# A change to a kernel

A Trainium2 kernel in raw Bass. Each change is traced through the code before it is run; then its result is given, and at the end why.

## The inputs

The reference program's inputs, by name, type and shape:

~~~text
x: float32 [4, 1024, 256]
ctx_768: float32 [4, 64, 192]
L0_xattn_Wq1: float32 [256, 1024]
L0_xattn_Wk1: float32 [256, 1024]
L0_xattn_Wv1: float32 [256, 1024]
L0_xattn_Wo1: float32 [1024, 256]
L0_xattn_bo1: float32 [256]
L0_xattn_Wq2: float32 [256, 1024]
L0_xattn_Wk2: float32 [192, 1024]
L0_xattn_Wv2: float32 [192, 1024]
L0_xattn_Wo2: float32 [1024, 256]
L0_xattn_bo2: float32 [256]
L0_xattn_Wp: float32 [256, 2048]
L0_xattn_bp: float32 [2048]
L0_xattn_W2: float32 [1024, 256]
L0_xattn_b2: float32 [256]
L0_xattn_g1: float32 [256]
L0_xattn_be1: float32 [256]
L0_xattn_g2: float32 [256]
L0_xattn_be2: float32 [256]
L0_xattn_g3: float32 [256]
L0_xattn_be3: float32 [256]
~~~

## The kernel

This version passes the check below. Parts that the changes do not touch are left out, as marked.

~~~python
from collections import namedtuple
from contextlib import ExitStack
import concourse.bass as bass
from concourse import mybir
from concourse.alu_op_type import AluOpType as ALU
F32 = mybir.dt.float32
F32R = mybir.dt.float32r
ACT = mybir.ActivationFunctionType
AX = mybir.AxisListType
PART = 128
BANK = 512
EPS = 1e-5
SEMAPHORES = """
    x_first_loaded x_loaded0 x_loaded1 cols1_loaded cols_loaded ctx_loaded wkv2_loaded0 wkv2_loaded1 wkv2_loaded2 wkv2_loaded3 rests_loaded0 rests_loaded1 rests_loaded2 rests_loaded3 wqk_loaded wv_loaded wq2_loaded wo2_loaded
    wo1_loaded rows_loaded bp_loaded keys2_stored values2_stored keys2_loaded values2_loaded wp_loaded w2_loaded
    xf_loaded0 xf_loaded1 xf_loaded2 xf_loaded3 x1_stored x2_stored y_stored
# ... lines 17 to 25 stand in the diff
class Waits:
    def __init__(self, engine):
        self.engine, self.seen = engine, {}
    def wait_ge(self, semaphore, value):
        if self.seen.get(semaphore.name, 0) < value:
            self.engine.wait_ge(semaphore, value)
            self.seen[semaphore.name] = value
def numbered(keys):
    return {key: i + 1 for i, key in enumerate(keys)}
def block_kernel(nc, x, ctx, Wq1, Wk1, Wv1, Wo1, bo1, Wq2, Wk2, Wv2, Wo2, bo2, Wp, bp, W2, b2,
                 g1, be1, g2, be2, g3, be3, out):
    B, N, DIM = x.shape
    M, CD = ctx.shape[1:]
    INNER = Wq1.shape[1]
    DH = 64
    HEADS = INNER // DH
    HB = HEADS // 2
    HA = HEADS // 4
    SCALE = DH ** -0.5
    FF = W2.shape[0]
    KT = DIM // PART
    PAIRS = HEADS // 2
    TILES = N // PART
    CHUNKS = N // BANK
    TPC = BANK // PART
# ... lines 51 to 57 left out
    PRING = PAIRS + 1
# ... lines 59 to 61 left out
    TERMS = ((0, 0), (0, 1), (1, 0))
    FIRST = ((0, 0),)
    stack = ExitStack()
    with stack:
        def sb(name, shape, dt=F32):
            return stack.enter_context(nc.sbuf_tensor(name, shape, dt))
        def ps(name, shape):
            return stack.enter_context(nc.psum_tensor(name, shape, F32))
        def overlay(*specs):
            with ExitStack() as scope:
                return [scope.enter_context(nc.sbuf_tensor(n, [PART, *shape], dt)) for n, shape, dt in specs]
        ident = sb("ident", [PART, PART])
        eps = sb("eps", [PART, 1])
        fetched = sb("fetched", [PART, B + 2])
        cols = sb("cols", [PART, 6, KT])
        bp_col = sb("bp_col", [PART, 2 * FT])
        rows = sb("rows", [PART, 3, DIM])
# ... lines 79 to 85 stand in the diff
        sd = sb("sd", [PART, NT])
        rs1 = sb("rs1", [PART, TILES])
        rs2 = sb("rs2", [PART, NT])
        rs3 = sb("rs3", [PART, NT])
        negmean = sb("negmean", [PART, TILES])
        nmax = sb("nmax", [PART, 2, TPC, CHUNKS])
        pick = sb("pick", [PART, PART], F32R)
# ... lines 93 to 120 stand in the diff
        _, wo1_last, oT_last_hi, _, oT_last_lo = overlay(
            ("before_vT", [(PRING + TILES) * N], F32), ("wo1_last", [2, PAIRS, DIM], F32R),
            ("oT_last_hi", [PAIRS, PART], F32R), ("acc_between", [N], F32), ("oT_last_lo", [PAIRS, PART], F32R))
        wo1_hi = wv[:, :, :, :].rearrange("p w k n -> p (w k n)")
        _, wo1_in = overlay(
            ("kept_all", [(PRING + TILES) * N + TILES * BANK + (2 * ARING + 5) * BANK + 8 * N + PART
                          + 10 * KT * PART + 3 * KT * BANK], F32), ("wo1_in", [PAIRS, DIM], F32))
        _, wo1_made = overlay(("oT_first", [PRING - 2, N], F32), ("wo1_made", [PAIRS, DIM], F32R))
        (wkv2, wkv2_rest, _, wq2, wq2T, _, keys2, kv2, wo2, ctx_sb, ctxT) = overlay(
# ... lines 130 to 134 left out
            ("oT_last", [N], F32),
# ... lines 136 to 140 left out
        (values2,) = overlay(("values2", [B // 2, PAIRS, 2, DIM], F32))
        QF = 2 * FF // 4
        (wp0, wp1, wp2, wp3, _, crossB, valuesB_lo, turned_lo0, turned_lo1, w2, _, turned_lo2, _, valuesA, valuesA_lo, _,
         crossA, probs0, probs1, probs2, nmax2, lsum2, rsum2, _, turned0, turned1, turned2, valuesB) = overlay(
            *((f"wp{q}", [2, KT, 2, QF // 2], F32R) for q in range(4)),
            ("oT_rest", [N], F32),
# ... lines 147 to 163 left out
        (wp0_in, wp1_in, wp2_in, wp3_in, _, w2_in) = overlay(
            *((f"wp{q}_in", [2, KT, 2, QF // 2], F32) for q in range(4)), ("before_w2", [9 * N], F32),
            ("w2_in", [2, FT, DIM], F32))
# ... lines 167 to 170 left out
        (_, uT0, _, uT1, _, gate, _, u_full) = overlay(
            ("wp_kept", [9 * N], F32),
            ("uT0", [2, FT, BANK], F32R),
            ("w2_kept", [7 * N], F32),
            ("uT1", [2, FT, BANK], F32R),
            ("crossA_kept", [N], F32),
# ... lines 177 to 184 left out
        banks = {"S0a": SC[0][:, 0:BANK], "S0b": SC[0][:, BANK:], "S1a": SC[1][:, 0:BANK],
                 "S1b": SC[1][:, BANK:], "T0": FS[:, 0:BANK], "T1": FS[:, BANK:], "PV": PX[:, 0:BANK], "PJ": PX[:, BANK:]}
# ... lines 187 to 190 left out
        x1_dram = nc.dram_tensor("x_middle1", (B - 1, PART, TILES, DIM), F32, kind="Internal").ap()
        x2_dram = nc.dram_tensor("x_middle2", (NCH // 2, PART, TPC, DIM), F32, kind="Internal").ap()
# ... lines 193 to 204 left out
        rows_of_a, rows_of_v = numbered(ROWS_A), numbered(key for key in TURNS if key not in ROWS_A)
        def full_by_a(key, k):
            return key[0] == 1 and key[1] < CHUNKS or k == 0 and (key not in ROWS_A or key[1] % 2)
        full_a = numbered((key, k) for key in TURNS for k in range(KT) if full_by_a(key, k))
        full_v = numbered((key, k) for key in TURNS for k in range(KT) if not full_by_a(key, k))
        stat_of = numbered(
# ... lines 211 to 214 left out
            + [key for i in range(NT + 3) for key in
               [(3, i - 3)] * (i >= 3) + [(2, TILES * (B - 1) + i)] * (i < TILES)])
        root_of = numbered([(1, 0), (1, B)] + [(1, b) for b in range(1, B)] + [(2, 0), (2, B - 1), (2, B), (3, 0), (3, 1)])
        root2 = {cc: root_of[(2, 0) if ORDER[cc // CHUNKS] < B - 1 else (2, B - 1 + cc % CHUNKS)] for cc in range(NCH)}
        bias_of = numbered([(1, t) for t in range(NT)] + [(2, i) for i in range(NT)])
# ... lines 220 to 225 stand in the diff
        def turned_by(key, k=KT - 1):
            return KT * turn_of[key] + k + 1
        def xf_loads(n):
            return n // 4 + (1 if n % 4 < CHUNKS else 0) - (1 if n >= NCH else 0)
        def weights_of(P):
            c = (P % PAIRS) * PART
            return slice(c, c + PART)
        CTX_BANKS = ("S0a", "S0b", "S1a", "S1b", "PV", "PJ")
        TURN_BANKS = ("T0", "T1", "PV", "PJ")
        WQ2_BANKS = ("PV", "PJ", "S1a", "S1b")
        def fold_banks(n):
            return CTX_BANKS[2 * n % 6], CTX_BANKS[2 * n % 6 + 1]
        PASS_BANKS = (("T0", "T1"), ("PV", "PJ"))
# ... lines 239 to 244 left out
        def slot(C):
            P, c = divmod(C, CHUNKS)
            (b, n), D = divmod(C, BC), C // (4 * CHUNKS)
            jobs, between = [], []
            if n - BC + 4 in range(CHUNKS if b + 1 < B else 1):
                between += [("ln", next_norm(b, n - BC + 4), k) for k in range(KT)]
            if C % (4 * CHUNKS) == 4 * CHUNKS - 1 and D + 1 < GROUPS:
# ... lines 252 to 262 stand in the diff
        def out1_tiles(C):
            b, n = divmod(C, BC)
            return [(b - 1, TPC * (n - 1) + t) for t in range(TPC)] if b and n in (1, 2) else []
        def ring_pieces(b):
            first = PAIRS * b % PRING
            m = min(PAIRS, PRING - first)
            return [(slice(first, first + m), slice(0, m))] + [(slice(0, PAIRS - m), slice(m, PAIRS))] * (m < PAIRS)
# ... lines 270 to 279 left out
        def _(e):
            need = Waits(e)
            free = dict.fromkeys(banks, ((s.const, 0),))
# ... lines 283 to 286 left out
            def turn_half(key, k, bank):
                need.wait_ge(*rows_there(key))
                need.wait_ge(s.const, 3)
# ... lines 290 to 294 left out
                free[bank] = ((s.hT_lo, turned_by(key, k)),)
            def turn_norm(key, through=("T0", "T1")):
                for k, bank in enumerate(through):
                    turn_half(key, k, bank)
            def normed(key):
                need.wait_ge(s.hT_hi, turned_by(key))
                need.wait_ge(s.hT_lo, turned_by(key))
# ... lines 302 to 308 stand in the diff
                        bank = TURN_BANKS[2 * a + k]
                        need.wait_ge(s.ctx_loaded, 16)
                        need.wait_ge(s.const, 3)
                        bank_free(bank)
                        e.transpose(banks[bank][0:rows_k, 0:PART], ctx_sb[:, a, k * PART:k * PART + rows_k],
                                    ident[:, :]).then_inc(s.ctx_turned, 1)
                        free[bank] = ((s.ctx_copied, 2 * a + k + 1),) + (((s.ctx_copied_a, a + 1),) if k else ())
            def context_products(g):
                need.wait_ge(s.ctx_copied, 4)
# ... lines 318 to 324 left out
                need.wait_ge(s.ctx_copied_a, 2)
                need.wait_ge(rests_loaded[g], 32)
                for n in range(4 * g, 4 * g + 4):
                    i, p = CTX_ORDER[n]
                    bank = CTX_BANKS[n % 6]
                    r = slice(n % 2 * CREST, (n % 2 + 1) * CREST)
# ... lines 331 to 333 left out
                    free[bank] = ((s.kv2_a, n + 1),)
# ... lines 335 to 346 left out
            def fold_keys(p):
                need.wait_ge(s.wq2T_in, KT)
                need.wait_ge(s.wq2T_in_v, KT if p >= 4 else 0)
                need.wait_ge(s.kv2_a, ctx_of[0, p])
# ... lines 351 to 357 left out
                for semaphore, bank in zip((s.keys2_v, s.keys2_a), fold_banks(p)):
                    free[bank] = ((semaphore, p + 1),)
            def fold_values(n):
# ... lines 361 to 363 left out
                for o in range(2):
                    p = 2 * half + o
                    need.wait_ge(s.kv2_a, ctx_of[1, p])
# ... lines 367 to 371 left out
                for head, bank in enumerate(fold_banks(n % 2)):
                    free[bank] = ((s.values2_a, 2 * n + head + 1),)
            def project_qk(P, u, bank="PJ"):
                kind, c = (1 if u < 2 else 0), u % 2
# ... lines 376 to 378 left out
                for i, (w, h) in enumerate(TERMS):
                    for k in range(KT):
                        last = e.matmul(banks[bank], wqk[:, P % 2, w, kind, k, :],
# ... lines 382 to 384 left out
                free[bank] = ((s.split_lo, qk_of[P, u]),)
            def project_v(D, jt, bank="PJ"):
# ... lines 387 to 389 left out
                for i, (h, w) in enumerate(TERMS):
                    for k in range(KT):
                        last = e.matmul(banks[bank], hT[:, h, k, jt * PART:(jt + 1) * PART], wv[:, w, k, :],
                                        start=(i == k == 0), stop=(i == 2 and k == KT - 1))
                last.then_inc(s.v_projected, 1)
                free[bank] = ((s.v_copied, TILES * D + jt + 1),)
            def first_score(C, t, half, head):
                P, c = C // CHUNKS, C % CHUNKS
                bank = PASS_BANKS[head][half]
                need.wait_ge(s.split_hi, qk_of[P, 2 + c])
                need.wait_ge(s.split_hi, qk_of[P, half])
# ... lines 401 to 408 stand in the diff
            def score(R, part, head):
# ... lines 410 to 415 stand in the diff
                        need.wait_ge(s.split_lo, qk_of[P, u])
# ... lines 417 to 428 stand in the diff
                D, p = C // (4 * CHUNKS), C // CHUNKS % 4
                need.wait_ge(s.v_copied, TILES * D + jt + 1)
                need.wait_ge(s.exponential, R + 1)
                bank = products_bank(C)
                if jt == 0:
                    bank_free(bank)
                for head in range(2):
                    c0 = p * PART + head * DH
                    last = e.matmul(banks[bank][head * DH:(head + 1) * DH, :], vT[:, v_slot(D, jt), c0:c0 + DH],
                                    pT[:, jt, head, :], start=(jt == 0), stop=(jt == TILES - 1))
                last.then_inc(s.attended, 1)
                if jt == TILES - 1:
                    free[bank] = ((s.oT_written, C + 1),)
# ... lines 442 to 448 left out
            def out1_whole(b, t, bank):
# ... lines 450 to 452 left out
                for p in range(PAIRS):
                    last = e.matmul(banks[bank][:, 0:DIM], oT[:, (PAIRS * b + p) % PRING, t * PART:(t + 1) * PART],
# ... lines 455 to 576 left out
            for p in range(PAIRS):
                if p == 5:
                    turn_half((1, 1), 1, "T1")
# ... lines 580 to 586 left out
            for i in range(TILES):
                project_v(0, i, ("S0a", "S0b", "S1a", "S1b")[i % 4])
            project_qk(0, 3, "PJ")
            project_qk(1, 0, "S1a")
            project_qk(1, 2, "S1b")
            for C in range(NC):
# ... lines 593 to 599 stand in the diff
                        for head in range(2):
                            first_score(*next_part(C + 1, jt), head)
                for jt in range(TILES):
                    attend(TILES * C + jt)
                whole_array(slot(C))
            for i in range(NT + 3):
# ... lines 606 to 619 left out
                elif i < TILES:
# ... lines 621 to 629 left out
                    if f == 5 and c + 1 < NCH:
                        turn_norm((3, c + 1))
                    if c and f % 2 == 1:
                        ffn_down(c - 1, f // 2)
        @block.vector
# ... lines 635 to 642 stand in the diff
            def stats1(b, t):
                if b == 0 and t < TPC:
                    need.wait_ge(s.x_first_loaded, 16)
                else:
                    need.wait_ge(x_loaded[b % 2], 16 * (b // 2 + 1))
                ln_stats(xres[:, b % 2, t, :], mv1[:, t, :], (1, TILES * b + t))
            def ln_inverse(rs, root):
                need.wait_ge(s.ln_root, root_of[root])
                e.reciprocal(rs, sd[:, 0:rs.shape[-1]]).then_inc(s.ln_rstd, 1)
            def negate_means(mv, b):
                need.wait_ge(s.ln_turned, KT * CHUNKS * b)
                e.tensor_scalar(negmean[:, :], mv, -1.0, None, ALU.mult).then_inc(s.ln_negated, 1)
            def ln_rows(key, root, src, mv, rs, slots=range(TPC)):
                need.wait_ge(s.ln_rstd, root)
                need.wait_ge(s.ln_turned, KT * turn_of[key])
                for j in slots:
                    e.tensor_scalar(xn[:, j, :], src(j), mv[:, j, 0:1], rs[:, j:j + 1],
                                    ALU.subtract, ALU.mult).then_inc(s.ln_rows, 1)
            def norm1(i):
                t0 = i * TPC
                ln_rows((1, i), root_of[1, B * i], lambda j: xres[:, 0, t0 + j, :], mv1[:, t0:t0 + TPC], rs1[:, t0:t0 + TPC])
            def norm2(i, slots):
                t0 = TILES * ORDER[i // CHUNKS] + TPC * (i % CHUNKS)
                need.wait_ge(xf_loaded[i % 4], 16 * xf_loads(i))
                ln_rows((2, i), root2[i], lambda j: xf[:, i % 4, j, :], mv2[:, t0:t0 + TPC], rs2[:, t0:t0 + TPC], slots)
            def norm3(i, slots=range(TPC)):
                t0 = TPC * FORDER[i]
                need.wait_ge(xf_loaded[i % 4], 16 * xf_loads(NCH + i))
                ln_rows((3, i), root_of[3, int(t0 >= NT - TILES)], lambda j: xf[:, i % 4, j, :], mv3[:, t0:t0 + TPC],
                        rs3[:, t0:t0 + TPC], slots)
            def turn_half(key, k, bank):
                hi, lo = (hT[:, w, k, key[1] % 2 * BANK:(key[1] % 2 + 1) * BANK] for w in range(2))
                need.wait_ge(s.hT_hi, turned_by(key, k))
                if (key, k) in full_v:
                    need.wait_ge(s.cols_loaded, 64)
                    which = key[0] - 1
                    e.tensor_scalar(banks[bank], banks[bank], cols[:, 2 * which, k:k + 1],
                                    cols[:, 2 * which + 1, k:k + 1], ALU.mult, ALU.add).then_inc(s.hT_full_v, 1)
                    need.wait_ge(s.hT_full_v, full_v[key, k])
                else:
                    need.wait_ge(s.hT_full, full_a[key, k])
                e.tensor_tensor(lo, banks[bank], hi.bitcast(F32), ALU.subtract).then_inc(s.hT_lo, 1)
            def turn_norm(key, through=("T0", "T1")):
                for k, bank in enumerate(through):
                    turn_half(key, k, bank)
            def context_turn():
                bpt = PART // M
                for a in range(2):
                    for k, rows_k in ((0, PART), (1, CREST)):
                        need.wait_ge(s.ctx_turned, 2 * a + k + 1)
                        e.tensor_copy(ctxT[0:rows_k, k, a * bpt:(a + 1) * bpt, :],
                                      banks[TURN_BANKS[2 * a + k]][0:rows_k, 0:PART].rearrange("p (b m) -> p b m", b=bpt)
                                      ).then_inc(s.ctx_copied, 1)
            def fold_keys(p):
                need.wait_ge(s.keys2_product, p + 1)
                need.wait_ge(s.ctx_product, 2 * PAIRS)
                e.tensor_scalar(keys2[:, :, :, p * PART:p * PART + DH],
                                banks[fold_banks(p)[0]].rearrange("p (k b m) -> p b k m", k=KT, b=B), SCALE, None, ALU.mult
                                ).then_inc(s.keys2_v, 1)
            def turn_wq2():
                for k in range(KT):
# ... lines 704 to 716 stand in the diff
                e.tensor_reduce(nmax[:, head, t, half:half + 1], banks[PASS_BANKS[head][half]], AX.X, ALU.max,
                                negate=True).then_inc(s.row_max, 1)
            def gather_max(C):
                need.wait_ge(s.row_max, passed(C, TPC - 1, CHUNKS - 1, 1))
                need.wait_ge(s.max_turned, C)
                need.wait_ge(s.maxima_zeroed, 1)
                e.tensor_reduce(maxima[:, :, 0:TPC], nmax[:, :, :, :], AX.X, ALU.min).then_inc(s.max_in, 1)
            def turn_max(C):
                need.wait_ge(s.max_in, C + 1)
                need.wait_ge(s.const, 8)
                need.wait_ge(s.shift_in, C)
                for head in range(2):
                    for q in range(0, PART, SQUARE):
                        last = e.transpose(maxima_T[head * DH:head * DH + SQUARE, q:q + SQUARE],
                                           maxima[q:q + SQUARE, head, :])
                last.then_inc(s.max_turned, 1)
            def fold_sums(C):
                need.wait_ge(s.probs_added, (TILES - 1) * (C + 1))
                need.wait_ge(s.summed, C)
                e.tensor_reduce(folded[:, :], acc[:, C % ARING].rearrange("p h (b n) -> p (h b) n", n=SQUARE), AX.X, ALU.add,
                                apply_transpose=True).then_inc(s.acc_folded, 1)
            def invert_sums(C, bank):
                need.wait_ge(s.summed, C + 1)
                for head in range(2):
                    r = slice(head * DH, (head + 1) * DH)
# ... lines 742 to 747 left out
            def split_wo1(q):
                hi, lo = (w[:, 2 * q:2 * q + 2, :] for w in (wo1_made, wo1))
                need.wait_ge(s.wo1_made_a, q + 1)
                e.tensor_tensor(lo, wo1_in[:, 2 * q:2 * q + 2, :], hi.bitcast(F32), ALU.subtract).then_inc(s.wo1_lo, 1)
# ... lines 752 to 768 left out
            def split_keys(k, half):
                hi, lo = (keys_hl[0][:, w, k, half * BANK:(half + 1) * BANK] for w in range(2))
# ... lines 771 to 781 left out
            def exponential2(i):
# ... lines 783 to 794 left out
                need.wait_ge(s.shift_in, NC)
                e.tensor_tensor(P3[:, HB:], s3[:, HB:], nm[:, HB:].unsqueeze(2).to_broadcast([PART, HB, M]), ALU.add
                                ).then_inc(s.soft_sub, 1)
            def turn2(i):
# ... lines 799 to 801 left out
                for half in range(2):
                    hi, lo = (part[:, 4 * half:4 * half + 4, :].rearrange("p j n -> p (j n)") for part in turned[i % 3])
                    need.wait_ge(s.p2T_a, 2 * i + half + 1)
                    e.tensor_tensor(lo, banks[f"T{half}"], hi.bitcast(F32), ALU.subtract).then_inc(s.p2T_v, 1)
# ... lines 806 to 813 left out
            def ffn_up(c, f):
# ... lines 815 to 819 left out
                e.scalar_tensor_tensor(u_full[:, i % 3, :], banks[("S0b", "S1b")[f % 2]], bp_col[:, f:f + 1],
                                       gate[:, i % 4, :], ALU.add, ALU.mult).then_inc(s.gated, 1)
# ... lines 822 to 824 left out
                e.tensor_tensor(uT[c % 2][:, 1, f, :], u_full[:, i % 3, :], uT[c % 2][:, 0, f, :].bitcast(F32),
                                ALU.subtract).then_inc(s.u_lo, 1)
# ... lines 827 to 928 left out
        def _(e):
            need = Waits(e)
            def ln_root(var, root, stat):
                need.wait_ge(s.ln_agg, stat_of[stat])
                need.wait_ge(s.const, 4)
                need.wait_ge(s.ln_rstd, root_of[root] - 1)
                e.activation(sd[:, 0:var.shape[-1]], var, ACT.Sqrt, bias=eps[:, 0:1]).then_inc(s.ln_root, 1)
            def norm_rows(key, src, rs, t0):
                need.wait_ge(s.ln_negated, key[1] // CHUNKS if key[0] == 1 else B)
                need.wait_ge(s.ln_rstd, root_of[key[0], key[1] // CHUNKS])
                need.wait_ge(s.ln_turned, KT * turn_of[key])
                n = TPC * (rows_of_a[key] - 1)
                for j in range(TPC):
                    e.activation(xn[:, j, :], src(j), ACT.Identity, bias=negmean[:, t0 + j:t0 + j + 1]
                                 ).then_inc(s.ln_centred, 1)
                for j in range(TPC):
                    need.wait_ge(s.ln_centred, n + j + 1)
                    e.activation(xn[:, j, :], xn[:, j, :], ACT.Copy, scale=rs[:, t0 + j:t0 + j + 1]
                                 ).then_inc(s.ln_rows_a, 1)
# ... lines 948 to 954 left out
            def hT_free(key):
                norm, i = key
                if norm == 1 and i >= CHUNKS:
                    b = i // CHUNKS
                    need.wait_ge(s.qk_projected, qk_of[PAIRS * b - 1, 2 + i % CHUNKS])
                    need.wait_ge(s.v_projected, GROUPS_B * TILES * b)
                elif norm == 2 and i < CHUNKS:
                    need.wait_ge(s.qk_projected, qk_of[PAIRS * B - 1, 2 + i])
# ... lines 963 to 969 left out
            def turn_half(key, k, bank):
# ... lines 971 to 976 left out
                e.activation(hT[:, 0, k, c * BANK:(c + 1) * BANK], banks[bank], ACT.Identity, bias=b, scale=g
                             ).then_inc(s.hT_hi, 1)
                if (key, k) in full_a:
                    need.wait_ge(s.hT_hi, turned_by(key, k))
                    e.activation(banks[bank], banks[bank], ACT.Identity, bias=b, scale=g).then_inc(s.hT_full, 1)
# ... lines 982 to 984 left out
            def context_turn():
                bpt = PART // M
                for a in range(2):
                    need.wait_ge(s.ctx_copied, 2 * a + 2)
                    e.copy(ctxT[CREST:PART, 1, a * bpt:(a + 1) * bpt, :],
                           banks[TURN_BANKS[2 * a + 1]][0:CREST, 0:PART].rearrange("p (b m) -> p b m", b=bpt)
                           ).then_inc(s.ctx_copied_a, 1)
            def context_product(n):
                i, p = CTX_ORDER[n]
                need.wait_ge(s.ctx_product, n + 1)
                e.copy(kv2[:, i, p, :], banks[CTX_BANKS[n % 6]][:, 0:B * M]).then_inc(s.kv2_a, 1)
            def turn_wq2():
                for k in range(KT):
                    need.wait_ge(s.wq2_turned, 2 * k + 1)
                    e.copy(wq2T[:, 0:4, k * PART:(k + 1) * PART],
                           banks[WQ2_BANKS[2 * k]].rearrange("p (j n) -> p j n", j=4)).then_inc(s.wq2T_in, 1)
            def fold_keys(p):
                need.wait_ge(s.keys2_product, p + 1)
                need.wait_ge(s.ctx_product, 2 * PAIRS)
                e.activation(keys2[:, :, :, p * PART + DH:(p + 1) * PART],
                             banks[fold_banks(p)[1]].rearrange("p (k b m) -> p b k m", k=KT, b=B), ACT.Copy, scale=SCALE
                             ).then_inc(s.keys2_a, 1)
            def fold_values(n):
                half, b2 = divmod(n, B // 2)
                need.wait_ge(s.values2_product, n + 1)
                need.wait_ge(s.keys2_product, PAIRS)
                for head, bank in enumerate(fold_banks(n % 2)):
# ... lines 1012 to 1023 stand in the diff
                need.wait_ge(s.values2_product, PAIRS // 2 * (B // 2))
                if D:
                    need.wait_ge(s.attended, (4 * CHUNKS * D - 1) * TILES + jt + 1)
                e.copy(vT[:, v_slot(D, jt), :], banks[bank]).then_inc(s.v_copied, 1)
            def exponential(R):
                jt = R % TILES
                need.wait_ge(s.scored, 2 * R + 2)
# ... lines 1031 to 1034 left out
                e.activation(pT[:, jt].rearrange("p h n -> p (h n)"), SC[R % 2][:, :], ACT.Exp
                             ).then_inc(s.exponential, 1)
            def make_shift(C):
                need.wait_ge(s.max_turned, C + 1)
                need.wait_ge(s.mask_made, 1)
                need.wait_ge(s.scored, 2 * TILES * C)
                for t in range(TPC):
                    last = e.activation(shift[:, t * PART:(t + 1) * PART], maxima_T[:, :], ACT.Copy,
                                        scale=mask[:, t:t + 1])
                last.then_inc(s.shift_in, 1)
            def write_oT(C):
# ... lines 1046 to 1053 left out
                e.copy(oT[:, P % PRING, c * BANK:(c + 1) * BANK], banks[products_bank(C)]).then_inc(s.oT_written, 1)
            def split_wo1(q):
                need.wait_ge(s.wo1_loaded, 16)
                need.wait_ge(s.values2_stored, 16)
                e.copy(wo1_made[:, 2 * q:2 * q + 2, :], wo1_in[:, 2 * q:2 * q + 2, :]).then_inc(s.wo1_made_a, 1)
# ... lines 1059 to 1085 left out
            def split_keys(j, k):
                hi, lo = (keys_hl[j % 2][:, w, k, :] for w in range(2))
                need.wait_ge(s.keys2_loaded, 16 * (j + 1))
                e.copy(hi, lo.bitcast(F32)).then_inc(s.keys2_hi, 1)
            def split_values(j, half):
                hi, lo = (part[:, 4 * half:4 * half + 4, :] for part in values[j % 2])
# ... lines 1092 to 1094 left out
                e.copy(hi, lo.bitcast(F32)).then_inc(s.values2_hi, 1)
            def exponential2(i):
# ... lines 1097 to 1101 left out
                need.wait_ge(s.scored, 2 * ROUNDS)
                need.wait_ge(s.shift_in, NC)
# ... lines 1104 to 1116 left out
            def ffn_up(c, f):
# ... lines 1118 to 1126 left out
                e.copy(uT[c % 2][:, 0, f, :], u_full[:, i % 3, :]).then_inc(s.u_hi, 1)
            def fetch_table(function, n):
                need.wait_ge(s.const, 4)
# ... lines 1130 to 1213 left out
        def _(e):
            need = Waits(e)
            def split_weights(raw, hi, lo, semaphore, n):
                e.tensor_scalar(hi, raw, 1.0, 1.0, ALU.mult, ALU.mult).then_inc(semaphore, 1)
                need.wait_ge(semaphore, 2 * n + 1)
                e.tensor_tensor(lo, raw, hi.bitcast(F32), ALU.subtract).then_inc(semaphore, 1)
# ... lines 1220 to 1249 left out
            def add_probs(R):
                C, jt = R // TILES, R % TILES
                total = acc[:, C % ARING]
                need.wait_ge(s.exponential, R + 1)
                if jt == 1:
                    need.wait_ge(s.acc_folded, C - ARING + 1 if C >= ARING else 0)
                    e.tensor_tensor(total, pT[:, jt - 1], pT[:, jt], ALU.add).then_inc(s.probs_added, 1)
                else:
                    need.wait_ge(s.probs_added, (TILES - 1) * C + jt - 1)
                    e.tensor_tensor(total, total, pT[:, jt], ALU.add).then_inc(s.probs_added, 1)
            def scale_oT(C):
                there = oT[:, C // CHUNKS % PRING, C % CHUNKS * BANK:(C % CHUNKS + 1) * BANK]
                need.wait_ge(s.sum_inverse, C + 1)
                need.wait_ge(s.oT_written, C + 1)
                e.tensor_tensor(there, there, sums[:, C % 2, :], ALU.mult).then_inc(s.oT_scaled, 1)
            def split_oT(C, b, t):
                j = t % TPC
                hi, lo = oT_parts[t % 2]
# ... lines 1268 to 1277 left out
            def split_last(t):
# ... lines 1279 to 1282 left out
                for there, pairs in ring_pieces(b):
                    last = e.tensor_tensor(oT_last_lo[:, pairs, :], oT[:, there, t * PART:(t + 1) * PART],
                                           oT_last_hi[:, pairs, :].bitcast(F32), ALU.subtract)
                last.then_inc(s.oT_lo, 1)
            def scale2(i):
                P3 = probs[i % 3][:, :].rearrange("p (h m) -> p h m", h=HEADS)
                need.wait_ge(s.soft_inverse, i + 1)
                e.tensor_tensor(P3, P3, rsum2[:, i % 2, :].unsqueeze(2).to_broadcast([PART, HEADS, M]), ALU.mult
                                ).then_inc(s.scaled2, 1)
            def split_keys(j, k, half):
                hi, lo = (keys_hl[j % 2][:, w, k, half * BANK:(half + 1) * BANK] for w in range(2))
                need.wait_ge(s.keys2_hi, KT * j + k + 1)
                last = e.tensor_tensor(lo, lo.bitcast(F32), hi.bitcast(F32), ALU.subtract)
                if half:
                    last.then_inc(s.keys2_lo, 1)
            def split_values(j, half):
                hi, lo = (part[:, 4 * half:4 * half + 4, :] for part in values[j % 2])
                need.wait_ge(s.values2_hi, 2 * j + half + 1)
                e.tensor_tensor(lo, lo.bitcast(F32), hi.bitcast(F32), ALU.subtract).then_inc(s.values2_lo, 1)
            def split_ffn(n):
                q, f4 = n // 2, FT // 4
                need.wait_ge(s.wp_loaded, 16 * 8)
                need.wait_ge(s.w2_loaded, 16)
                if n % 2:
                    part = slice(q * f4, (q + 1) * f4)
                    split_weights(w2_in[:, 1, part], w2[:, 0, part], w2[:, 1, part], s.ffn_split, n)
# ... lines 1309 to 1315 stand in the diff
                            pattern=[[-1, PART]], channel_multiplier=1).then_inc(s.const, 1)
            e.memset(eps[:, :], EPS).then_inc(s.const, 1)
            e.memset(maxima_T[:, :], 0.0).then_inc(s.const, 1)
            e.memset(pick[:, :].bitcast(F32), 0.0).then_inc(s.const, 1)
            need.wait_ge(s.const, 6)
            for r in (0, DH):
                e.memset(pick[r:r + TPC, :].bitcast(F32), 1.0).then_inc(s.const, 1)
            need.wait_ge(s.const, 8)
            e.tensor_tensor(mask[:, :], ident[:, 0:TPC], ident[:, DH:DH + TPC], ALU.add).then_inc(s.mask_made, 1)
# ... lines 1325 to 1334 left out
            need.wait_ge(s.const, 8)
# ... lines 1336 to 1341 left out
            for C in range(NC):
                (P, c), (b, n) = divmod(C, CHUNKS), divmod(C, BC)
# ... lines 1344 to 1379 left out
        def _(e):
# ... lines 1381 to 1418 left out
            for i, w in enumerate((Wk2, Wv2)):
                for half in range(2):
                    part = slice(half * INNER // 2, (half + 1) * INNER // 2)
                    rest = slice(half * INNER // 4, (half + 1) * INNER // 4)
                    e.dma_start(wkv2[:, i, part], w[0:PART, part]).then_inc(wkv2_loaded[2 * i + half], 16)
# ... lines 1424 to 1445 left out
            need.wait_ge(s.keys2_a, PAIRS)
            need.wait_ge(s.keys2_v, PAIRS)
            e.dma_start(keys2_dram, keys2[:, :, :, :].rearrange("p b k n -> p b (k n)")).then_inc(s.keys2_stored, 16)
            need.wait_ge(s.values2_a, PAIRS * (B // 2))
            e.dma_start(values2_dram, values2[:, :, :, :, :]).then_inc(s.values2_stored, 16)
            load_x(1)
            for P in range(B * PAIRS):
# ... lines 1453 to 1469 left out
                if P % PAIRS == 1 and b:
# ... lines 1471 to 1473 left out
                    need.wait_ge(s.ln_agg, stat_of[2, TILES * b - 1])
# ... lines 1475 to 1481 left out
            need.wait_ge(s.scored, 2 * ROUNDS - 4 * TILES)
            load_keys2(0)
            need.wait_ge(s.scored, 2 * ROUNDS)
            need.wait_ge(s.shift_in, NC)
# ... lines 1486 to 1500 left out
            for i in range(NCH // 2):
# ... lines 1502 to 1510 left out
                need.wait_ge(s.ln_agg, stat_of[3, TPC * (i + 1) - 1])
                load_x1(i + NCH // 2)
            for i in range(NCH):
                b, t0 = ORDER[FORDER[i] // CHUNKS], FORDER[i] % CHUNKS * TPC
                pieces = [slice(0, TPC)] if i + 1 < NCH else [slice(j, j + 1) for j in range(TPC)]
                for part in pieces:
                    need.wait_ge(s.y_added, TPC * i + part.stop)
                    e.dma_start(out[b, (t0 + part.start) * PART:(t0 + part.stop) * PART, :].rearrange(
                        "(t p) d -> p t d", p=PART), xf[:, i % 4, part]).then_inc(s.y_stored, 16)
# ... lines 1520 to 1545 left out
~~~

## The check

Each version is built for the chip and then run in the instruction-level simulator with its race detector on. The run must end, and the outputs must be finite and agree with the reference within bounds. A version can fail by a data race, a semaphore race, a deadlock, NaN or inf, wrong values, a read of memory that it has not written, or a refusal by the build. The simulator fills memory that was never written with NaN and refuses most reads of bytes that still belong to an earlier tile. The race detector takes semaphore waits and drains, with what follows from them, as order. Queue order serves between TensorE's matmuls and transposes, except in the row-tile case below; on another engine it does not order a compute instruction's write after an earlier compute instruction's read, whatever the distance. It also counts as data races, when nothing orders them, two engines on one PSUM bank and 32-partition quadrant, reads included; two matmuls from different row tiles of one tiling mode into one bank and quadrant; and two Pool instructions in which different Q7 cores both read or both write the same 16 partitions, the cores being counted from each operand's start partition. A wait on an engine's compute instruction covers its earlier compute instructions. Most reads of SBUF or PSUM bytes last written under another tensor's name are refused, padding included.

## Change 1, to the kernel above

~~~diff
--- before.py
+++ after.py
@@ -17,9 +17,9 @@
     const mask_made quads_made maxima_zeroed wqk_split wv_split ffn_split probs_added bias_added bias3_added scaled2 keys2_lo
     ctx_turned ctx_product wq2_turned keys2_product values2_product ln_turned qk_projected v_projected first_scored0 first_scored1
     scored attended acc_folded summed out1_product scored2 turned2 out2_product up_product down_product
-    ctx_copied wq2T_in_v keys2_v ln_stats ln_agg ln_rstd ln_rows ln_negated hT_full_v hT_lo split_lo row_max max_in max_turned
+    ctx_copied wq2T_in_v keys2_v ln_stats ln_agg ln_rstd ln_rows ln_negated hT_full_v hT_lo keys_changed split_lo row_max max_in max_turned
     sum_inverted sum_inverse oT_scaled oT_hi oT_lo wo1_made_a wo1_lo wo1_stored wo1_lo_stored wo1_hi wo1_again wo1_last x1_added x2_added soft_max soft_sub soft_sum soft_inverse p2T_v gated u_lo y_added
-    ln_root ln_centred ln_rows_a hT_hi hT_full ctx_copied_a kv2_a wq2T_in keys2_a values2_a split_hi v_copied shift_in exponential oT_written
+    ln_root ln_centred ln_rows_a hT_hi hT_full ctx_copied_a kv2_a wq2T_in keys2_a values2_a keys_rounded keys_copied split_hi v_copied shift_in exponential oT_written
     keys2_hi keys2_lo_v exp2_first exp2 p2T_a gelu u_hi values2_hi values2_lo
 """
 Semaphores = namedtuple("Semaphores", SEMAPHORES.split())
@@ -79,7 +79,7 @@
         xres = sb("xres", [PART, 2, TILES, DIM])
         hT = sb("hT", [PART, 2, KT, N], F32R)
         xn = sb("xn", [PART, TPC, DIM])
-        stats = sb("stats", [PART, TILES, 6])
+        stats = sb("stats", [PART, TPC, 6])
         mv1 = sb("mv1", [PART, TILES, 2])
         mv2 = sb("mv2", [PART, NT, 2])
         mv3 = sb("mv3", [PART, NT, 2])
@@ -93,28 +93,34 @@
         mask = sb("mask", [PART, TPC])
         SQUARE = 32
         maxima = sb("maxima", [PART, 2, SQUARE])
-        ones = sb("ones", [PART, DH])
+        keys_full = sb("keys_full", [PART, BANK // 2])
         QB = BANK // SQUARE
         quads = sb("quads", [PART, PART])
         folded = sb("folded", [PART, 2 * QB])
         rsum = sb("rsum", [PART, QB])
-        (oT, pT, vT, acc, _, qk1, sums, qk0, shift, maxima_T, raw_qk, wqk, raw_v, wv, wo1) = overlay(
+        (oT, pT, vT, acc, shift, qk1, sums, qk0, maxima_T, raw_qk, wqk, raw_v, wv, wo1) = overlay(
             ("oT", [PRING, N], F32),
             ("pT", [TILES, 2, BANK], F32),
             ("vT", [TILES, BANK], F32),
             ("acc", [ARING, 2, BANK], F32),
-            ("acc_rest_kept", [2, BANK], F32),
-            ("qk1", [4, N], F32R),
+            ("shift", [BANK], F32R),
+            ("qk1", [4 * N + BANK], F32R),
             ("sums", [2, BANK], F32),
-            ("qk0", [4, N], F32R),
-            ("shift", [BANK], F32R),
+            ("qk0", [4 * N + BANK], F32R),
             ("maxima_T", [PART], F32),
             ("raw_qk", [2, KT, PART], F32),
             ("wqk", [2, 2, 2, KT, PART], F32R),
             ("raw_v", [KT, BANK], F32),
             ("wv", [2, KT, BANK], F32R),
             ("wo1", [PAIRS, DIM], F32R))
-        qk = (qk0, qk1)
+        PAIR = BANK // 2
+        queries1 = [tile[:, 0:2 * N].rearrange("p (w n) -> p w n", w=2) for tile in (qk0, qk1)]
+        keys_lo = [tile[:, 2 * N:3 * N].rearrange("p (c n) -> p c n", c=CHUNKS) for tile in (qk0, qk1)]
+        keys_hi = [tile[:, 3 * N:].rearrange("p (c n) -> p c n", c=CHUNKS) for tile in (qk0, qk1)]
+        def key_part(P, w, r, jt):
+            c, t = divmod(jt, TPC)
+            start = t * PART if w else (t + 2) % TPC * PART
+            return (keys_lo if w else keys_hi)[P % 2][r, c, start:start + PART]
         _, *places = overlay(("oT_kept", [PRING, N], F32),
                              *((f"oT_part{n}", [PAIRS, PART], F32R) for n in range(4)))
         oT_parts = (places[0:2], places[2:4])
@@ -220,6 +226,7 @@
         CTX_ORDER = [(i, TPC * half + p) for i in range(2) for half in range(PAIRS // TPC) for p in (0, 2, 1, 3)]
         ctx_of = numbered(CTX_ORDER)
         qk_of = numbered((P, u) for P in range(B * PAIRS) for u in (0, 2, 1, 3))
+        keys_of = numbered((P, u) for P in range(B * PAIRS) for u in range(CHUNKS))
         def rows_there(key):
             return ((s.ln_rows_a, TPC * rows_of_a[key]) if key in rows_of_a
                     else (s.ln_rows, TPC * rows_of_v[key]))
@@ -252,11 +259,11 @@
                 between += [("v", D + 1, jt) for jt in range(TILES)]
             through = ("PV", "T0") if between and between[0][0] == "ln" else ("PV", "S0b", "S1a")
             if 1 <= C < NC - 1:
-                jobs += [("sum", C - 1, "T1")]
+                jobs += [("sum", C - 1, "S1b")]
             jobs += [(*job, through[i % len(through)]) for i, job in enumerate(between)]
             after = P + 1 + c
             if after < B * PAIRS:
-                jobs += [("qk", after, 1 - c, "S1b")]
+                jobs += [("qk", after, 1 - c, "T1")]
             if after < B * PAIRS:
                 jobs += [("qk", after, 3 - c, "PJ")]
             return jobs + [("out1", *tile, through[i % len(through)]) for i, tile in enumerate(out1_tiles(C))]
@@ -302,7 +309,7 @@
             def rouse(n):
                 need.wait_ge(s.const, 1)
                 for _ in range(n):
-                    e.matmul(banks["S1b"][0:DH, 0:DH], ones[:, :], ones[:, :], start=True, stop=True)
+                    e.matmul(banks["S1b"][0:DH, 0:DH], sums[:, 0, 0:DH], sums[:, 0, 0:DH], start=True, stop=True)
             def context_turn():
                 for a in range(2):
                     for k, rows_k in ((0, PART), (1, CREST)):
@@ -401,8 +408,7 @@
                 bank_free(bank)
                 q0, r = c * BANK + t * PART, slice(head * DH, (head + 1) * DH)
                 for m, (w, h) in enumerate(FIRST):
-                    last = e.matmul(banks[bank], qk[P % 2][r, w, q0:q0 + PART],
-                                    qk[P % 2][r, 2 + h, half * BANK:(half + 1) * BANK],
+                    last = e.matmul(banks[bank], queries1[P % 2][r, w, q0:q0 + PART], keys_hi[P % 2][r, half, PAIR:],
                                     start=(m == 0), stop=(m == len(FIRST) - 1))
                 last.then_inc(first_scored[head], 1)
                 free[bank] = ((s.row_max, passed(C, t, half, head)),)
@@ -410,6 +416,7 @@
                 C, jt = R // TILES, R % TILES
                 P, c = C // CHUNKS, C % CHUNKS
                 bank, r = SC[R % 2][:, head * BANK:(head + 1) * BANK], slice(head * DH, (head + 1) * DH)
+                fresh = jt % TPC < 2
                 if part < len(TERMS):
                     for u in (2 + c, jt // TPC):
                         need.wait_ge(s.split_hi, qk_of[P, u])
@@ -417,12 +424,15 @@
                     if part == 0:
                         bank_free(f"S{R % 2}" + "ab"[head])
                     h, w = TERMS[part]
-                    queries, keys = slice(c * BANK, (c + 1) * BANK), slice(jt * PART, (jt + 1) * PART)
-                    e.matmul(bank, qk[P % 2][r, 2 + h, keys], qk[P % 2][r, w, queries], start=(part == 0), stop=False)
-                else:
+                    last = e.matmul(bank, key_part(P, h, r, jt), queries1[P % 2][r, w, c * BANK:(c + 1) * BANK],
+                                    start=(fresh and part == 0), stop=(not fresh and part == len(TERMS) - 1),
+                                    skip_group_check=not fresh)
+                elif fresh:
                     need.wait_ge(s.shift_in, C + 1)
                     need.wait_ge(s.const, 8)
-                    e.matmul(bank, pick[r, :], shift[r, :], start=False, stop=True).then_inc(s.scored, 1)
+                    last = e.matmul(bank, pick[r, :], shift[r, :], start=False, stop=True)
+                if part == len(TERMS) - (0 if fresh else 1):
+                    last.then_inc(s.scored, 1)
                     free[f"S{R % 2}" + "ab"[head]] = ((s.exponential, R + 1),)
             def attend(R):
                 C, jt = R // TILES, R % TILES
@@ -593,7 +603,7 @@
                 for jt in range(TILES):
                     if C == NC - 1 and jt == TILES - 2:
                         sum_quads(C - 1, "T0")
-                    for part in range(len(TERMS) + 1):
+                    for part in range(len(TERMS) + (jt % TPC < 2)):
                         for head in range(2):
                             score(TILES * C + jt, part, head)
                     if C + 1 < NC:
@@ -635,8 +645,8 @@
         def _(e):
             need = Waits(e)
             def ln_stats(src, mv_of, key):
-                n, slot = stat_of[key], key[1] % TILES
-                need.wait_ge(s.ln_agg, n - TILES if n > TILES else 0)
+                n, slot = stat_of[key], stat_of[key] % TPC
+                need.wait_ge(s.ln_agg, n - TPC if n > TPC else 0)
                 e.bn_stats(stats[:, slot, :], src).then_inc(s.ln_stats, 1)
                 need.wait_ge(s.ln_stats, n)
                 e.bn_aggr(mv_of, stats[:, slot, :]).then_inc(s.ln_agg, 1)
@@ -704,13 +714,25 @@
                     need.wait_ge(s.wq2_turned, 2 * k + 2)
                     e.tensor_copy(wq2T[:, 4:8, k * PART:(k + 1) * PART],
                                   banks[WQ2_BANKS[2 * k + 1]].rearrange("p (j n) -> p j n", j=4)).then_inc(s.wq2T_in_v, 1)
+            def change_keys(P, u, bank):
+                n, later = keys_of[P, u], banks[bank][:, PAIR:]
+                need.wait_ge(s.keys_rounded, n)
+                need.wait_ge(s.keys_copied, n)
+                e.tensor_tensor(later, later, keys_full[:, :], ALU.subtract).then_inc(s.keys_changed, 1)
+                e.tensor_tensor(keys_lo[P % 2][:, u, 0:PAIR], banks[bank][:, 0:PAIR],
+                                keys_hi[P % 2][:, u, PAIR:2 * PAIR].bitcast(F32), ALU.subtract)
+                need.wait_ge(s.keys_changed, n)
+                need.wait_ge(s.split_hi, qk_of[P, u])
+                e.tensor_tensor(keys_lo[P % 2][:, u, PAIR:], later, keys_hi[P % 2][:, u, 0:PAIR].bitcast(F32),
+                                ALU.subtract).then_inc(s.split_lo, 1)
+            def split_queries(P, u, bank):
+                span = slice((u - 2) * BANK, (u - 1) * BANK)
+                need.wait_ge(s.split_hi, qk_of[P, u])
+                hi, lo = (queries1[P % 2][:, w, span] for w in range(2))
+                e.scalar_tensor_tensor(lo, banks[bank], SCALE, hi.bitcast(F32), ALU.mult, ALU.subtract
+                                       ).then_inc(s.split_lo, 1)
             def split_qk(P, u, bank="PJ"):
-                kind, c = (1 if u < 2 else 0), u % 2
-                span = slice(c * BANK, (c + 1) * BANK)
-                need.wait_ge(s.split_hi, qk_of[P, u])
-                hi, lo = (qk[P % 2][:, 2 * kind + w, span] for w in range(2))
-                e.scalar_tensor_tensor(lo, banks[bank], SCALE if kind == 0 else 1.0, hi.bitcast(F32),
-                                       ALU.mult, ALU.subtract).then_inc(s.split_lo, 1)
+                (change_keys if u < 2 else split_queries)(P, u, bank)
             def row_max(C, t, half, head):
                 need.wait_ge(first_scored[head], TILES * C + CHUNKS * t + half + 1)
                 need.wait_ge(s.max_in, C)
@@ -1012,12 +1034,18 @@
                     e.copy(values2[:, b2, 2 * half:2 * half + 2, head, :],
                            banks[bank].rearrange("p (o n) -> p o n", o=2)).then_inc(s.values2_a, 1)
             def split_qk(P, u, bank="PJ"):
-                kind, c = (1 if u < 2 else 0), u % 2
                 need.wait_ge(s.qk_projected, qk_of[P, u])
                 if P >= 2:
                     need.wait_ge(s.scored, 4 * TILES * (P - 1))
-                e.activation(qk[P % 2][:, 2 * kind, c * BANK:(c + 1) * BANK], banks[bank], ACT.Copy,
-                             scale=SCALE if kind == 0 else 1.0).then_inc(s.split_hi, 1)
+                if u >= 2:
+                    e.activation(queries1[P % 2][:, 0, (u - 2) * BANK:(u - 1) * BANK], banks[bank], ACT.Copy, scale=SCALE
+                                 ).then_inc(s.split_hi, 1)
+                    return
+                need.wait_ge(s.keys_changed, keys_of[P, u] - 1)
+                e.copy(keys_full[:, :], banks[bank][:, 0:PAIR]).then_inc(s.keys_copied, 1)
+                e.copy(keys_hi[P % 2][:, u, PAIR:], banks[bank]).then_inc(s.keys_rounded, 1)
+                need.wait_ge(s.keys_changed, keys_of[P, u])
+                e.copy(keys_hi[P % 2][:, u, 0:PAIR], banks[bank][:, PAIR:]).then_inc(s.split_hi, 1)
             def copy_v(D, jt, bank="PJ"):
                 n = TILES * D + jt
                 need.wait_ge(s.v_projected, n + 1)
@@ -1309,7 +1337,7 @@
                 else:
                     split_weights(wp_in[q][:, 1], wp[q][:, 0], wp[q][:, 1], s.ffn_split, n)
             FFN_SPLITS = [i for i in range(TILES + 6, NT) if i % TILES in (6, 7, 0)]
-            e.memset(ones[:, :], 1.0).then_inc(s.const, 1)
+            e.memset(sums[:, 0, 0:DH], 1.0).then_inc(s.const, 1)
             e.memset(ident[:, :], 0.0).then_inc(s.const, 1)
             need.wait_ge(s.const, 2)
             e.affine_select(out=ident[:, :], in_=ident[:, :], compare_op=ALU.not_equal, fill=1.0, base=0,
~~~

### Trace

1. Hunks in order.
- Semaphores `keys_changed`, `keys_rounded`, `keys_copied` are added.
- `stats` shrinks from TILES to TPC slots.
- `ones` goes and `keys_full` [128, 256] comes. `acc_rest_kept` goes, `shift` moves before `qk1`, and `qk0`/`qk1` become flat `4 * N + BANK`, with views `queries1`, `keys_lo`, `keys_hi`, `key_part`.
- `keys_of` numbers the key projections.
- `slot`: "sum" moves to S1b, the key projection to T1.
- `rouse` reads `sums[:, 0, 0:DH]`.
- `first_score` reads the new views.
- `score`: tiles with `jt % TPC >= 2` accumulate onto the bank without `start` and without the shift matmul; the loop over `part` follows.
- `ln_stats`: slot and `ln_agg` wait use TPC.
- VectorE: `change_keys`, `split_queries`.
- ScalarE `split_qk`: three copies for keys.
- GpSimd memsets `sums` instead of `ones`.

2. Sizes. `u` in (0, 2, 1, 3) with `c = u % 2` gives CHUNKS = 2, N = 1024, TILES = 8, TPC = 4, PAIR = 256. The flat tile has 4608 elements: queries 0:2048, `keys_lo` 2048:3072 as 2 × 512, `keys_hi` 3072:4608 as 2 × 768. `keys_hi[:, u, PAIR:]` is 512 wide, matching a bank. Shapes agree.

3. Overlay. Before `sums`: old 1024 + 4096 = 5120 elements, new 512 + 4608 = 5120. After `sums`: old 4096 + 512, new 4608. So `sums`, `maxima_T` and everything later keep their offsets. Plain tensors grow by 1024 − 256 − 96 = 672 bytes; the total cannot be formed. `oT_last_lo` starts 2048 elements after the start of `acc`. With ARING = 2 that was `acc_rest_kept` and is now `shift` plus the first 512 of `qk1`. ARING and the waits of `split_last` are left out; this concerns only the end of attention.

4. Values. For a key bank K of 512 columns: `keys_full` = K[0:256]; `keys_hi[256:768]` = rounded K; `later` becomes K[256:512] − K[0:256]; `keys_hi[0:256]` = that difference rounded; `keys_lo[0:256]` = K[0:256] − `keys_hi[256:512]`; `keys_lo[256:512]` = difference − `keys_hi[0:256]`. `key_part` high starts for t = 0, 1, 2, 3 are 256, 384, 0, 128; low starts are 0, 128, 256, 384. Tiles 0 and 1 get the plain keys, tiles 2 and 3 the difference against tiles 0 and 1. The pairs match.

5. Accumulation in `score`. R = 8C + jt uses `SC[R % 2]`. jt = 0 starts SC0, one bank per head, and adds the shift; jt = 2 adds the difference terms onto it, giving tile 2's score with the shift kept. jt = 1, 3 do the same on SC1; jt = 4, 5 start afresh; jt = 6, 7 add. The Trainium skill, "PSUM — Partial Sum Buffer", states that the written-bits stay set until a starting matmul covers the bank, and that ScalarE does not alter them. Between jt = 0 and 2 only jt = 1's `score`, on SC1, and `first_score`, on T0, T1, PV, PJ, run; at jt = 6 of the last chunk `sum_quads` uses T0. `bank_free` at part 0 waits for `exponential` ≥ R − 1, so the read of round R − 2 has ended. `scored` still rises once per head per round: at part 3 when fresh, at part 2 otherwise. `2 * R + 2` holds.

6. `ln_stats`. n = 1..4 take slots 1, 2, 3, 0; n = 5 takes slot 1 after `ln_agg` ≥ 1, the `bn_aggr` that read it; any n waits for n − 4. The reuse is closed by `need.wait_ge(s.ln_agg, n - TPC ...)`.

7. `rouse`. `sums[:, 0, 0:DH]` is written by the first memset under the name `sums`, and `rouse` waits for `const` ≥ 1. The operand is fp32 in SBUF, as `ones` was. Whether the early overlay (`wkv2` … `ctxT`) covers these bytes depends on lines 130 to 140, which are left out.

8. Banks in `slot`. S1b and T1 both pass through the `free` table; `project_qk` sets `free[bank]` to `split_lo`, which the last instruction of `change_keys` raises and which covers the earlier VectorE ones. After "sum" on S1b, jt = 1 of the next chunk restarts that bank. Key order: the prologue ends with (1, 0); c = 0 gives (P+1, 1), c = 1 gives (P+2, 0), which is the `keys_of` sequence 1, 2, 3, 4, ….

9. Legality and SBUF order in the key split. Each `tensor_tensor` has one PSUM input and starts at partition 0; the PSUM write is fp32. `keys_full` is overwritten only after `keys_changed` ≥ n − 1, its only reader. VectorE's writes to `keys_lo` follow `keys_rounded`, hence ScalarE's `scored` wait for P ≥ 2. The third VectorE instruction waits for `keys_changed` and `split_hi`. ScalarE now waits on VectorE in mid-function; whether that closes a cycle depends on the engines' main loops, left out.

10. PSUM access in the key split, for (0, 0), n = 1.
- A1 `e.copy(keys_full, banks[bank][:, 0:PAIR])` raises `keys_copied`.
- A2 `e.copy(keys_hi[...PAIR:], banks[bank])` raises `keys_rounded`.
- V1 waits for both, rewrites `later`, raises `keys_changed` to 1. It is ordered after A1 and A2.
- V2 `e.tensor_tensor(keys_lo[...0:PAIR], banks[bank][:, 0:PAIR], ...)` follows with no wait and no increment.
- A3 waits for `keys_changed` ≥ 1, then `e.copy(keys_hi[...0:PAIR], banks[bank][:, PAIR:])` raises `split_hi`.
- V3 waits for `split_hi`, so it is ordered after A3.

Is V2 ordered against A3? A3's wait covers V1 and earlier VectorE instructions; V2 comes after V1 and is not covered. In the other direction, `need.wait_ge(s.split_hi, qk_of[P, u])` stands after V2 and holds back V3 only. Both are released by the end of V1. Columns 0:256 and 256:512 lie in one 512-column, 2 KiB bank, on all 128 partitions. The same page of the Trainium skill states that a ScalarE read and a VectorE read on one bank and quadrant collide even at disjoint columns, and the check counts such a pair as a data race. No printed line separates V2 from A3, and both functions are printed whole.

11. Later trips. (1, 0) on S1a has n = 3, (1, 1) on T1 has n = 4, and the last has n = 2 · B · PAIRS. Each repeats the V2/A3 pair with the same two waits, so the gap recurs at every key projection.

12. Weighing. Shapes, values, counts and the accumulation scheme hold. The open points are the 672 bytes of growth, the place of `sums` under the early overlay, a possible cycle from ScalarE's new wait, and `oT_last_lo` over `shift`; each rests on lines left out and is only possible. The V2/A3 pair is unordered on every schedule and arises at the first key projection, before any score. The forecast is a data race: VectorE and ScalarE reading the same PSUM bank with nothing between them.

Verdict before the run: it fails with a data race (chance of passing: 7 in 100).

### Result

The version failed with a data race.

~~~text
PsumBankConflict: PSUM bank conflict (core 0): Activation READ(score0) and the earlier DVE READ(score0) both use PSUM bank 0, partitions 0-31, and nothing orders them: the earlier instruction is DVE instruction #46 and engine Activation is only synchronized with DVE instructions through #45.
Prior Instruction I-13606 : DVE TensorTensor out=[dt.float32r@qk0_set+2048:[[4608, 128], [1, 256]]] in=[dt.float32@score0_set:[[1024, 128], [1, 256]], dt.float32@qk0_set+3328:[[4608, 128], [1, 256]]] op=AluOpType.subtract 
Current Instruction I-19533 : ACT TensorCopy wait:S[keys_changed]>=1 out=[dt.float32r@qk0_set+3072:[[4608, 128], [1, 256]]] in=[dt.float32@score0_set+256:[[1024, 128], [1, 256]]]  update:S[split_hi]++1
~~~

## Trying a fix

Step 10 found this: DVE #46 reads `score0` 0:256 and writes `qk0+2048`, so it is V2; A3 reads `score0+256` after `keys_changed>=1`, which covers DVE only through #45, V1. V2 must precede that increment; swapping V1 and V2 supplies this without another count.

~~~diff
--- before.py
+++ after.py
@@ -719,7 +719,7 @@
                 need.wait_ge(s.keys_rounded, n)
                 need.wait_ge(s.keys_copied, n)
-                e.tensor_tensor(later, later, keys_full[:, :], ALU.subtract).then_inc(s.keys_changed, 1)
                 e.tensor_tensor(keys_lo[P % 2][:, u, 0:PAIR], banks[bank][:, 0:PAIR],
                                 keys_hi[P % 2][:, u, PAIR:2 * PAIR].bitcast(F32), ALU.subtract)
+                e.tensor_tensor(later, later, keys_full[:, :], ALU.subtract).then_inc(s.keys_changed, 1)
                 need.wait_ge(s.keys_changed, n)
                 need.wait_ge(s.split_hi, qk_of[P, u])
~~~

The wait of A3 for `keys_changed` now covers both VectorE instructions, and the one before needs only `keys_rounded`, already awaited. The two share no written bytes, and every count stays the same, so the swap adds no cycle. What remains is what the first fault may have hidden: the end-of-attention overlay over `shift`, and the new mid-function wait against loops left out. Both look likely to hold. Chance of passing: 82 in 100.

The patched version passed the check.

The run confirms that no race is left under the check, and that the overlay over `shift` and ScalarE's new wait, which the forecast judged partly by left-out lines, pass it; the patched version was not run on a chip. The patch cures the fault. It gives up only the overlap of V2 with A3, which was the collision itself, and keeps all of the change. The swap is not the only mend: V2 could also stand after the wait for `split_hi`, which would put it after A3, so V2 need not precede the increment of `keys_changed` as the try says. That order was not run.

## Why change 1 failed

The check's rule decides: two engines on one PSUM bank and quadrant, reads included, need an order. Before the change, VectorE read the bank only after `need.wait_ge(s.split_hi, qk_of[P, u])`, raised by ScalarE's single read. A chip could be harmed too, where the two reads overlap in time (not run): the Trainium skill, "PSUM — Partial Sum Buffer", reports that colliding readers mostly get wrong data.

The trace in hindsight. Step 10 decided it, and it holds.

Steps 3, 7 and 9 rested on left-out lines: ARING, the waits of `split_last` and the space total; the early overlay over `sums`; the engines' main loops. The patched version differs from the failing one only in the order of two instructions, so it keeps the 672 bytes of growth, the moved `shift`, the memset of `sums`, ScalarE's wait on `keys_changed` and the accumulation without `start` of step 5. None of these fails the simulator check; on the chip they are not run.

To carry over. When a change makes two engines take turns on one PSUM bank and quadrant, check that the increment handing the bank over sits on the giving engine's last access to them in that turn, or on a later instruction whose completion covers that access. Reads count, and disjoint columns of the bank do not separate the two.
